# A change to a kernel

A Trainium2 kernel in Tile. Each change is traced through the code before it is run; then its result is given, and at the end why.

## The inputs

The reference program's inputs, by name, type and shape:

~~~text
x: float32 [2, 1024, 256]
ctx_1024: float32 [2, 77, 256]
mask_Bx1xSxS2_bk1: bool [2, 1, 1024, 77]
mask_Bx1xSxS2_ik1: int32 [2, 1, 1024, 77]
mask_BxSxS2_ik1: int32 [2, 1024, 77]
mask_BxS2_bf1: bool [2, 77]
L0_xattn_Wq: float32 [256, 256]
L0_xattn_bq: float32 [256]
L0_xattn_Wk: float32 [256, 256]
L0_xattn_bk: float32 [256]
L0_xattn_Wv: float32 [256, 256]
L0_xattn_bv: float32 [256]
L0_xattn_Wo: float32 [256, 256]
L0_xattn_bo: float32 [256]
L0_ffn_gate_w: float32 [8, 256]
L0_ffn_gate_b: float32 [8]
L0_ffn_expert_w: float32 [8, 256, 256]
L0_ffn_expert_b: float32 [8, 256]
L1_xattn_wq: float32 [256, 256]
L1_xattn_wk: float32 [256, 256]
L1_xattn_wv: float32 [256, 256]
L1_xattn_wo: float32 [256, 256]
L1_xattn_bo: float32 [256]
L1_ffn_rhs: float32 [256, 256]
L2_xattn_gamma: float32 [256]
L2_xattn_beta: float32 [256]
L2_ffn_gate_weight: float32 [8, 256]
L2_ffn_e_score_correction_bias: float32 [8]
L2_ffn_gate_proj: float32 [8, 128, 256]
L2_ffn_up_proj: float32 [8, 128, 256]
L2_ffn_down_proj: float32 [8, 256, 128]
L3_xattn_Wq: float32 [256, 1024]
L3_xattn_Wk: float32 [256, 256]
L3_xattn_Wv: float32 [256, 256]
L3_xattn_Wo: float32 [1024, 256]
L3_xattn_rel_pos_bias: float32 [16, 768]
L3_ffn_router_w: float32 [256, 8]
L3_ffn_router_b: float32 [8]
L3_ffn_w1: float32 [8, 256, 1024]
L3_ffn_b1: float32 [8, 1024]
L3_ffn_w2: float32 [8, 1024, 256]
L3_ffn_b2: float32 [8, 256]
L3_ffn_ow1: float32 [256, 1024]
L3_ffn_ob1: float32 [1024]
L3_ffn_ow2: float32 [1024, 256]
L3_ffn_ob2: float32 [256]
~~~

## The kernel

This version passes the check below. Parts that the changes do not touch are left out, as marked.

~~~python
from contextlib import ExitStack
import concourse.bass as bass
import concourse.tile as tile
from concourse import bass_isa, mybir
from concourse._compat import with_exitstack
F32 = mybir.dt.float32
BF16 = mybir.dt.bfloat16
U8 = mybir.dt.uint8
I32 = mybir.dt.int32
U32 = mybir.dt.uint32
AF = mybir.ActivationFunctionType
ALU = mybir.AluOpType
AX = mybir.AxisListType
PSUM = bass.MemoryType.PSUM
DRAM = bass.MemoryType.DRAM
P = 128
D = 256
KC = D // P
NB, S = 2, 1024
NT = NB * S
G, J = 4, 4
GT = P * J
L = 77
H = 16
HD = 16
E = 8
CAP = 320
HID = 1024
INTER = 128
RELW = S + L - 1
MAXREL = 768
EPS = 1e-5
MASKED = -1e30
MAGIC = 12582912.0
C_ID, C_TRI, C_BLK16, C_BLK64, C_EYE8, C_LT8, C_LT4, C_E320, C_TRASH, C_END = (
    0, 128, 256, 264, 266, 330, 394, 410, 418, 434
)
@with_exitstack
def tile_layers(ctx: ExitStack, tc: tile.TileContext, a: dict, out: bass.AP):
    nc = tc.nc
    cp = ctx.enter_context(tc.tile_pool(name="const", bufs=1))
    xp = ctx.enter_context(tc.tile_pool(name="xs", bufs=1))
    wp = ctx.enter_context(tc.tile_pool(name="w", bufs=6))
    work = ctx.enter_context(tc.tile_pool(name="work", bufs=2))
    st = ctx.enter_context(tc.tile_pool(name="st", bufs=3))
    ps2 = ctx.enter_context(tc.tile_pool(name="ps2", bufs=2, space=PSUM))
    ps1 = ctx.enter_context(tc.tile_pool(name="ps1", bufs=4, space=PSUM))
    dp = ctx.enter_context(tc.tile_pool(name="dram", bufs=1, space=DRAM))
    def pbig(name):
        return ps2.tile([P, 2, 512], F32, tag="p2", name=name)
    def pone(name):
        return ps1.tile([P, 512], F32, tag="p1", name=name)
    cst = cp.tile([P, C_END], F32, name="cst")
    nc.sync.dma_start(cst, a["consts"])
    ident = cst[:, C_ID : C_ID + P]
    xs = []
    for g in range(G):
        xg = xp.tile([P, J, D], F32, name=f"x{g}")
        nc.sync.dma_start(
            xg.rearrange("p j d -> p (j d)"),
            a["x"][g * GT : (g + 1) * GT, :].rearrange("(p j) d -> p (j d)", j=J),
        )
        xs.append(xg)
    ctxT = cp.tile([P, KC, NB, L], F32, name="ctxT")
    nc.sync.dma_start(ctxT, a["ctxT"].rearrange("(c p) b k -> p c b k", p=P))
    ctxn = cp.tile([L, NB, D], F32, name="ctxn")
    nc.sync.dma_start(ctxn, a["ctxn"].rearrange("b k d -> k b d"))
    neghalf = cp.tile([P, J], F32, name="neghalf")
    nc.gpsimd.memset(neghalf, -0.5)
    identb = cp.tile([P, P], BF16, name="identb")
    nc.vector.tensor_copy(identb, ident)
    ones = cp.tile([P, P], F32, name="ones")
    nc.gpsimd.memset(ones, 1.0)
    def rowvec(name, n=D, parts=P):
        t = cp.tile([parts, n], F32, name=f"r_{name}")
        nc.sync.dma_start(t, a[name].partition_broadcast(parts))
        return t
    def weight(shape, name):
        return wp.tile(shape, F32, tag="w", name=name)
    def load_square(dst, name):
        nc.sync.dma_start(dst, a[name].rearrange("(c p) n -> p c n", p=P))
    def layernorm(x, out_tile, name):
        stats = st.tile([P, J, 6], F32, tag="bns", name=f"bns_{name}")
        mv = st.tile([P, J, 2], F32, tag="mv", name=f"mv_{name}")
        rstd = st.tile([P, J], F32, tag="rstd", name=f"rstd_{name}")
        for j in range(J):
            nc.vector.bn_stats(stats[:, j, :], x[:, j, :])
            nc.vector.bn_aggr(mv[:, j, :], stats[:, j, :])
        nc.gpsimd.tensor_scalar(rstd, mv[:, :, 1], EPS, None, ALU.add)
        nc.gpsimd.tensor_tensor(rstd, rstd, neghalf, ALU.pow)
        for j in range(J):
            nc.vector.tensor_scalar(
                out_tile[:, j, :], x[:, j, :], mv[:, j, 0:1], rstd[:, j : j + 1],
                ALU.subtract, ALU.mult,
            )
    def normed(g, name, transposed=True):
        xn = work.tile([P, J, D], F32, tag="xn", name=f"xn_{name}")
        layernorm(xs[g], xn, name)
        if not transposed:
            return xn, None
        xnT = work.tile([P, KC, GT], F32, tag="xnT", name=f"xnT_{name}")
        pt = pbig(f"pxnT_{name}")
        for c in range(KC):
            for j in range(J):
                nc.tensor.transpose(
                    pt[:, c, j * P : (j + 1) * P], xn[:, j, c * P : (c + 1) * P], ident
                )
            if c == 0:
                nc.scalar.copy(xnT[:, c, :], pt[:, c, :])
            else:
                nc.vector.tensor_copy(xnT[:, c, :], pt[:, c, :])
        return xn, xnT
    def small_logits(xnT, w, name):
        pl = pone(f"pl_{name}")[:, : J * E].rearrange("p (j e) -> p j e", e=E)
        for j in range(J):
            for kc in range(KC):
                nc.tensor.matmul(
                    pl[:, j, :], xnT[:, kc, j * P : (j + 1) * P], w[:, kc, :],
                    start=(kc == 0), stop=(kc == KC - 1),
                )
        return pl
    def top_mask(v, n, k, name):
        lt = cst[:, C_LT8 : C_LT8 + 64] if n == 8 else cst[:, C_LT4 : C_LT4 + 16]
        lt = lt.rearrange("p (e i) -> p e i", i=n).unsqueeze(1).to_broadcast([P, J, n, n])
        other = v.unsqueeze(2).to_broadcast([P, J, n, n])
        this = v.unsqueeze(3).to_broadcast([P, J, n, n])
        gt = st.tile([P, J, n, n], F32, tag="tm_gt", name=f"gt_{name}")
        eq = st.tile([P, J, n, n], F32, tag="tm_eq", name=f"eq_{name}")
        rank = st.tile([P, J, n], F32, tag="tm_rank", name=f"rank_{name}")
        for j in range(J):
            nc.vector.tensor_tensor(gt[:, j], other[:, j], this[:, j], ALU.is_gt)
            nc.vector.tensor_tensor(eq[:, j], other[:, j], this[:, j], ALU.is_equal)
            nc.vector.tensor_tensor(eq[:, j], eq[:, j], lt[:, j], ALU.mult)
        nc.vector.tensor_tensor(gt, gt, eq, ALU.add)
        nc.vector.tensor_reduce(rank, gt, AX.X, ALU.add)
        m = st.tile([P, J, n], F32, tag="tm_m", name=f"m_{name}")
        nc.vector.tensor_scalar(m, rank, float(k), None, ALU.is_lt)
        return m
    def bc(v, n):
        return v.unsqueeze(len(v.shape)).to_broadcast([*v.shape, n])
    def load_mask(pool, name):
        t = pool.tile([P, G, J * L], a[name].dtype, name=name)
        nc.sync.dma_start(t, a[name].rearrange("(g p j) k -> p g (j k)", p=P, j=J))
        return t
    def mask_bias(mb, mask, op):
        for g in range(G):
            nc.vector.tensor_scalar(mb[:, g], mask[:, g], 0.0, MASKED, op, ALU.mult)
        return mb.rearrange("p g (j k) -> p g j k", k=L)
    def pipelined(n, *stages):
        for step in range(n + len(stages) - 1):
            for k, stage in enumerate(stages):
                if 0 <= step - k < n:
                    stage(step - k)
    def softmax16(s, scale, name):
        mx = st.tile([P, H], F32, tag="mx", name=f"mx_{name}")
        nc.vector.tensor_reduce(mx, s, AX.X, ALU.max)
        nc.gpsimd.tensor_tensor(s, s, bc(mx, L), ALU.subtract)
        nc.scalar.activation(s, s, AF.Exp, scale=scale)
        sm = st.tile([P, H], F32, tag="sm", name=f"sm_{name}")
        nc.vector.tensor_reduce(sm, s, AX.X, ALU.add)
        nc.vector.reciprocal(sm, sm)
        nc.gpsimd.tensor_tensor(s, s, bc(sm, L), ALU.mult)
    def transposed4(s, pool, name, n):
        pt = pone(f"pPT_{name}")[:L, :]
        for i in range(4):
            nc.tensor.transpose(pt[:, i * P : (i + 1) * P], s[:, i, :], ident)
        t = pool.tile([L, 4, P], F32, tag="PT", name=f"PT_{name}")
        tf = t.rearrange("k i q -> k (i q)")
        if n % 2 == 0:
            nc.scalar.copy(tf, pt)
        else:
            nc.vector.tensor_copy(tf, pt)
        return t
    def attention(lay, wnames, bo, mb, bq=None, bk=None, bv=None):
        w4 = weight([P, 4, KC, D], f"w_{lay}")
        for i, n in enumerate(wnames):
            load_square(w4[:, i], n)
        wq, wk, wv, wo = (w4[:, i] for i in range(4))
        bo_r = rowvec(bo)
        if bq is not None:
            bcol = cp.tile([P, 2, KC], F32, name=f"bcol_{lay}")
            with nc.allow_non_contiguous_dma(reason="two bias vectors by partition"):
                for i, n in enumerate((bq, bk)):
                    nc.sync.dma_start(bcol[:, i, :], a[n].rearrange("(c p) -> p c", p=P))
            bv_r = rowvec(bv, parts=L)
        with tc.tile_pool(name=f"at_{lay}", bufs=2) as ap:
            kblk, vblk = [], []
            for b in range(NB):
                pk = pone(f"pk_{lay}{b}")[:, : KC * L].rearrange("p (c k) -> p c k", k=L)
                for c in range(KC):
                    for kc in range(KC):
# ... lines 192 to 195 left out
                kT = ap.tile([P, KC, L], F32, tag="kT", name=f"kT_{lay}{b}")
# ... lines 197 to 203 left out
                kb = ap.tile([P, KC, E, L], F32, tag="kblk", name=f"kblk_{lay}{b}")
# ... lines 205 to 215 left out
                v = ap.tile([L, KC, 8, HD], F32, tag="v", name=f"v_{lay}{b}")
# ... lines 217 to 221 left out
                vb = ap.tile([L, KC, 8, 8, HD], F32, tag="vblk", name=f"vblk_{lay}{b}")
# ... lines 223 to 230 left out
            def queries(it):
# ... lines 232 to 238 left out
                qT = ap.tile([P, KC, GT], F32, tag="qT", name=f"qT_{lay}{g}")
                for c in range(KC):
# ... lines 241 to 246 left out
                    if bq is not None:
                        nc.scalar.activation(
                            qT[:, c, :], pq, AF.Identity, bias=bcol[:, 0, c : c + 1]
                        )
                    else:
                        nc.scalar.copy(qT[:, c, :], pq)
                qTs[g] = qT
            def scores(it):
                g, j = divmod(it, J)
                n = f"{lay}{g}{j}"
                s = ap.tile([P, H, L], F32, tag="s", name=f"s_{n}", bufs=3)
                for c in range(KC):
                    sc = pbig(f"psc_{n}{c}")
                    for i in range(2):
                        nc.tensor.matmul(
                            sc[:, i, : 4 * L], qTs[g][:, c, j * P : (j + 1) * P],
                            kblk[g // 2][:, c, 4 * i : 4 * i + 4, :].rearrange("p h k -> p (h k)"),
                            start=True, stop=True,
                        )
                    nc.vector.tensor_tensor(
                        s[:, 8 * c : 8 * c + 8, :].rearrange("p (i h) k -> p i h k", h=4),
                        sc[:, :, : 4 * L].rearrange("p i (h k) -> p i h k", k=L),
                        mb[:, g, j, :].unsqueeze(1).unsqueeze(1).to_broadcast([P, 2, 4, L]),
                        ALU.add,
                    )
                softmax16(s, 1.0 / HD**0.5, n)
                ss[it] = s
            def values(it):
                g, j = divmod(it, J)
                n, s = f"{lay}{g}{j}", ss.pop(it)
                pc = pone(f"pc_{n}")[:, : KC * P].rearrange("p (c q) -> p c q", q=P)
                for q4 in range(4):
                    pt = transposed4(s[:, 4 * q4 : 4 * q4 + 4, :], ap, f"{n}{q4}", q4)
                    for i in range(4):
                        c, h = divmod(4 * q4 + i, 8)
                        nc.tensor.matmul(
                            pc[:, c, :], vblk[g // 2][:, c, h].rearrange("k h d -> k (h d)"),
                            pt[:, i, :], start=(h == 0), stop=(h == 7),
                        )
                cT = ap.tile([P, KC, P], F32, tag="cT", name=f"cT_{n}")
                nc.scalar.copy(cT, pc)
                po = pone(f"po_{n}")[:, :D]
                for c in range(KC):
                    nc.tensor.matmul(
                        po, cT[:, c, :], wo[:, c, :], start=(c == 0), stop=(c == KC - 1)
                    )
                nc.vector.tensor_tensor(xs[g][:, j, :], xs[g][:, j, :], po, ALU.add)
            pipelined(G * J, queries, scores, values)
    def layer0_attention():
        attention(
            "a0", ["L0_xattn_Wq", "L0_xattn_Wk", "L0_xattn_Wv", "L0_xattn_Wo"], "L0_xattn_bo",
            mask_bias(mb0, mask0, ALU.not_equal), "L0_xattn_bq", "L0_xattn_bk", "L0_xattn_bv",
        )
    def layer0_ffn():
        ew = []
        for half in range(2):
            t = weight([P, KC, 4, D], f"ew{half}")
            for c in range(KC):
                nc.sync.dma_start(
                    t[:, c],
                    a["L0_ffn_expert_w"][4 * half : 4 * half + 4, c * P : (c + 1) * P, :]
                    .rearrange("e p o -> p e o"),
                )
            ew.append(t.rearrange("p c e o -> p c (e o)"))
        gw = cp.tile([P, KC, E], F32, name="gw0")
        nc.sync.dma_start(gw, a["gate0T"].rearrange("(c p) e -> p c e", p=P))
        gb = rowvec("L0_ffn_gate_b", E)
        eb = cp.tile([E, D], F32, name="eb0")
        nc.sync.dma_start(eb, a["L0_ffn_expert_b"])
        for g in range(G):
            n = f"f0{g}"
            _, xnT = normed(g, n)
            pl = small_logits(xnT, gw, n)
            lg = st.tile([P, J, E], F32, tag="lg", name=f"lg_{n}")
            nc.vector.tensor_tensor(
                lg, pl, gb.unsqueeze(1).to_broadcast([P, J, E]), ALU.add
            )
            keep = top_mask(lg, E, 2, n)
            mx = st.tile([P, J], F32, tag="gmx", name=f"gmx_{n}")
            nc.vector.tensor_reduce(mx, lg, AX.X, ALU.max)
            nc.vector.tensor_tensor(lg, lg, bc(mx, E), ALU.subtract)
            nc.scalar.activation(lg, lg, AF.Exp)
            nc.vector.tensor_tensor(lg, lg, keep, ALU.mult)
            nc.vector.tensor_reduce(mx, lg, AX.X, ALU.add)
            nc.vector.reciprocal(mx, mx)
            gate = st.tile([P, J, E], F32, tag="gate", name=f"gate_{n}")
            nc.vector.tensor_tensor(gate, lg, bc(mx, E), ALU.mult)
            pg = pone(f"pgT_{n}")[:E, :]
            for j in range(J):
                nc.tensor.transpose(pg[:, j * P : (j + 1) * P], gate[:, j, :], ident)
            gT = st.tile([E, J, P], F32, tag="gT", name=f"gT_{n}", bufs=2)
            nc.scalar.copy(gT.rearrange("e j p -> e (j p)"), pg)
            for j in range(J):
                x = xs[g][:, j, :]
                pb = pone(f"pb_{n}{j}")[:, :D]
                nc.tensor.matmul(pb, gT[:, j, :], eb, start=True, stop=True)
                nc.vector.tensor_tensor(x, x, pb, ALU.add)
                for half in range(2):
                    pe = pbig(f"pe_{n}{j}{half}")
                    for i in range(2):
                        for kc in range(KC):
                            nc.tensor.matmul(
                                pe[:, i, :], xnT[:, kc, j * P : (j + 1) * P],
                                ew[half][:, kc, i * 512 : (i + 1) * 512],
                                start=(kc == 0), stop=(kc == KC - 1),
                            )
                    for e in range(4):
                        nc.vector.scalar_tensor_tensor(
                            x, pe[:, e // 2, (e % 2) * D : (e % 2) * D + D],
                            gate[:, j, 4 * half + e : 4 * half + e + 1], x, ALU.mult, ALU.add,
                        )
    def layer1_attention():
        attention(
            "a1", ["L1_xattn_wq", "L1_xattn_wk", "L1_xattn_wv", "L1_xattn_wo"], "L1_xattn_bo",
            mask_bias(mask1.bitcast(F32), mask1, ALU.is_equal),
        )
    def quantize(dst, src, rs, tmp, vector_scale):
        if vector_scale:
            nc.vector.tensor_tensor(tmp, src, rs, ALU.mult)
            nc.vector.tensor_scalar(tmp, tmp, 127.0, -127.0, ALU.min, ALU.max)
            nc.vector.tensor_scalar(tmp, tmp, MAGIC, None, ALU.add)
        else:
            nc.vector.tensor_scalar(tmp, src, rs, 127.0, ALU.mult, ALU.min)
            nc.vector.tensor_scalar(tmp, tmp, -127.0, MAGIC, ALU.max, ALU.add)
        nc.vector.tensor_scalar(dst, tmp, MAGIC, None, ALU.subtract)
    def layer1_ffn():
        with tc.tile_pool(name="q8", bufs=2) as qp:
            rw = weight([P, KC, D], "rhs")
            load_square(rw, "L1_ffn_rhs")
            am = qp.tile([P, KC, D], F32, name="rhs_am", bufs=1)
            nc.gpsimd.partition_all_reduce(
                am.rearrange("p c n -> p (c n)"), rw.rearrange("p c n -> p (c n)"), P,
                bass_isa.ReduceOp.absmax,
            )
            rsc = qp.tile([P, D], F32, name="rhs_scale", bufs=1)
            nc.vector.tensor_tensor(rsc, am[:, 0, :], am[:, 1, :], ALU.max)
            nc.vector.tensor_scalar(rsc, rsc, 1e-12, 1.0 / 127.0, ALU.max, ALU.mult)
            rrs = qp.tile([P, D], F32, name="rhs_rs", bufs=1)
            nc.vector.reciprocal(rrs, rsc)
            rq = qp.tile([P, KC, D], BF16, name="rhs_q", bufs=1)
            quantize(
                rq, rw, rrs.unsqueeze(1).to_broadcast([P, KC, D]), am, True
            )
            for g in range(G):
                n = f"f1{g}"
                xn, _ = normed(g, n, transposed=False)
                lsc = st.tile([P, J], F32, tag="lsc", name=f"lsc_{n}")
                lrs = st.tile([P, J], F32, tag="lrs", name=f"lrs_{n}")
                nc.vector.tensor_reduce(lsc, xn, AX.X, ALU.max, apply_absolute_value=True)
                nc.vector.tensor_scalar(lsc, lsc, 1e-12, 1.0 / 127.0, ALU.max, ALU.mult)
                nc.vector.reciprocal(lrs, lsc)
                lq = qp.tile([P, J, D], BF16, tag="lq", name=f"lq_{n}")
                for j in range(J):
                    quantize(lq[:, j, :], xn[:, j, :], lrs[:, j : j + 1], xn[:, j, :], False)
                lqT = qp.tile([P, KC, J, P], BF16, tag="lqT", name=f"lqT_{n}")
                for c in range(KC):
                    pt = ps1.tile([P, J, P], BF16, tag="p1", name=f"plq_{n}{c}")
                    for j in range(J):
                        nc.tensor.transpose(pt[:, j, :], lq[:, j, c * P : (c + 1) * P], identb)
                    nc.scalar.copy(lqT[:, c], pt)
                for j in range(J):
                    x = xs[g][:, j, :]
                    pa = pone(f"pa_{n}{j}")[:, :D]
                    for kc in range(KC):
# ... lines 411 to 414 left out
                    y = qp.tile([P, D], F32, tag="y8", name=f"y8_{n}{j}")
# ... lines 416 to 419 left out
    def layer2_attention():
        mb = mask_bias(mask2.bitcast(F32), mask2, ALU.is_equal)
        gamma, beta = rowvec("L2_xattn_gamma"), rowvec("L2_xattn_beta")
        with tc.tile_pool(name="a2", bufs=2) as ap:
            ss, sums = {}, {}
            def scores(g):
# ... lines 426 to 437 left out
                s = ap.tile([P, J, L], F32, tag="s2", name=f"s_{n}")
                nc.vector.tensor_tensor(s, sc, mb[:, g], ALU.add)
                mx = st.tile([P, J], F32, tag="mx2", name=f"mx_{n}")
# ... lines 441 to 443 left out
                sm = st.tile([P, J], F32, tag="sm2", name=f"sm_{n}")
# ... lines 445 to 447 left out
            def values(g):
                n, b, sm = f"a2{g}", g // 2, sums.pop(g)
                pt = transposed4(ss.pop(g), ap, n, 0)
                o = ap.tile([P, J, D], F32, tag="o2", name=f"o_{n}")
                for j in range(J):
                    po = pone(f"po_{n}{j}")[:, :D]
                    nc.tensor.matmul(po, pt[:, j, :], ctxn[:, b, :], start=True, stop=True)
                    nc.scalar.activation(o[:, j, :], po, AF.Copy, scale=sm[:, j : j + 1])
                layernorm(o, o, f"{n}o")
                nc.gpsimd.tensor_tensor(
                    o, o, gamma.unsqueeze(1).to_broadcast([P, J, D]), ALU.mult
                )
                nc.gpsimd.tensor_tensor(xs[g], xs[g], o, ALU.add)
            pipelined(G, scores, values)
    def layer2_ffn():
# ... lines 463 to 469 left out
        gw = cp.tile([P, KC, E], F32, name="gw2")
        nc.sync.dma_start(gw, a["router2T"].rearrange("(c p) e -> p c e", p=P))
        gb = rowvec("L2_ffn_e_score_correction_bias", E)
        with tc.tile_pool(name="f2", bufs=2) as fp:
            for g in range(G):
# ... lines 475 to 477 left out
                sc = st.tile([P, J, E], F32, tag="sc", name=f"sc_{n}")
# ... lines 479 to 481 left out
                ch = st.tile([P, J, E], F32, tag="ch", name=f"ch_{n}")
# ... lines 483 to 486 left out
                gs = st.tile([P, J, 4], F32, tag="gs", name=f"gs_{n}")
# ... lines 488 to 491 left out
                cw = st.tile([P, J, E], F32, tag="cw", name=f"cw_{n}")
                nc.vector.tensor_tensor(cw, sc, keep, ALU.mult)
                tot = st.tile([P, J], F32, tag="tot", name=f"tot_{n}")
# ... lines 495 to 498 left out
                hT = fp.tile([P, E, GT], F32, tag="hT", name=f"hT_{n}")
                for e in range(E):
# ... lines 501 to 507 left out
                    sg = fp.tile([P, GT], F32, tag="sg", name=f"sg_{n}{e}")
# ... lines 509 to 527 left out
    KV = 4
    HD3 = 64
    def rope(dst_halves, ps, cos, sin, pool, parts, heads, name):
        t1 = pool.tile([parts, heads, HD3], F32, tag=f"r1_{heads}", name=f"r1_{name}")
        t2 = pool.tile([parts, heads, HD3], F32, tag=f"r2_{heads}", name=f"r2_{name}")
# ... lines 533 to 542 left out
        for dst in dst_halves:
            nc.gpsimd.tensor_tensor(dst, t1, t2, ALU.add)
    def layer3_attention():
# ... lines 546 to 552 left out
        with tc.tile_pool(name="a3", bufs=2) as ap, tc.tile_pool(name="a3c", bufs=1) as c3:
            cs = c3.tile([P, 2, 2, J, HD3], F32, name="cs")
# ... lines 555 to 560 left out
            csk = c3.tile([L, 2, HD3], F32, name="csk")
            nc.sync.dma_start(csk, a["ropek"].rearrange("i k d -> k i d"))
            m3 = c3.tile([P, NB, L], U8, name="m3")
            nc.sync.dma_start(m3, a["mask3"].partition_broadcast(P))
            mb3 = c3.tile([P, NB, L], F32, name="mb3")
            nc.vector.tensor_scalar(mb3, m3, 0.0, MASKED, ALU.is_equal, ALU.mult)
            kblk, vs = [], []
            for b in range(NB):
# ... lines 569 to 574 left out
                kd = c3.tile([L, KV, 2, HD3], F32, tag="kd", name=f"kd{b}")
# ... lines 576 to 585 left out
                kT = c3.tile([P, KV, L], F32, tag="kT3", name=f"kT3{b}")
                nc.scalar.copy(kT, pkT)
                kb = c3.tile([P, KV, 2, L], F32, name=f"kblk3{b}")
# ... lines 589 to 601 left out
                v = c3.tile([L, D], F32, name=f"v3{b}")
# ... lines 603 to 606 left out
            def queries(it):
# ... lines 608 to 611 left out
                rb = ap.tile([P, H, L], F32, tag="rb", name=f"rb_{n}")
# ... lines 613 to 627 left out
                q = ap.tile([P, H, HD3], F32, tag="q3", name=f"q_{n}")
# ... lines 629 to 633 left out
                qT = ap.tile([P, 8, P], F32, tag="qT3", name=f"qT_{n}")
# ... lines 635 to 643 left out
            def scores(it):
                g, j = divmod(it, J)
                n, qT, rb = f"a3{g}{j}", qTs.pop(it), rbs.pop(it)
                s = ap.tile([P, H, L], F32, tag="s3", name=f"s_{n}")
# ... lines 648 to 666 left out
            def values(it):
                g, j = divmod(it, J)
                n, s = f"a3{g}{j}", ss.pop(it)
                pc = pbig(f"pc_{n}").rearrange("p i (c q) -> p (i c) q", q=P)
                for q4 in range(4):
                    pt = transposed4(s[:, 4 * q4 : 4 * q4 + 4, :], ap, f"{n}{q4}", q4)
                    for i in range(4):
                        c, half = divmod(4 * q4 + i, 2)
                        nc.tensor.matmul(
                            pc[half * HD3 : (half + 1) * HD3, c, :],
                            vs[g // 2][:, q4 * HD3 : (q4 + 1) * HD3], pt[:, i, :],
                            start=True, stop=True,
                        )
                cT = ap.tile([P, 8, P], F32, tag="cT3", name=f"cT_{n}")
                nc.scalar.copy(cT[:, 0:4], pc[:, 0:4])
                nc.vector.tensor_copy(cT[:, 4:8], pc[:, 4:8])
                po = pone(f"po_{n}")[:, :D]
                for c in range(8):
                    nc.tensor.matmul(
                        po, cT[:, c, :], wo[:, c, :], start=(c == 0), stop=(c == 7)
                    )
                nc.vector.tensor_tensor(xs[g][:, j, :], xs[g][:, j, :], po, ALU.add)
            pipelined(G * J, queries, scores, values)
    NSLOT = E * CAP
    buf = dp.tile([NSLOT + NT, D], F32, name="buf")
    ybuf = dp.tile([NSLOT, D], F32, name="ybuf")
    def clear_slots():
        zero = cp.tile([P, D], F32, name="zero")
        nc.gpsimd.memset(zero, 0.0)
        nc.sync.dma_start(
            buf[:NSLOT, :].rearrange("(p r) d -> p r d", p=P),
            zero.unsqueeze(1).to_broadcast([P, NSLOT // P, D]),
        )
    def layer3_ffn():
        rw = cp.tile([P, KC, E], F32, name="rw3")
# ... lines 702 to 707 left out
        NH = HID // P
        b1c = cp.tile([P, E + 1, NH], F32, name="b1c")
# ... lines 710 to 715 left out
        carry = cp.tile([P, E], F32, name="carry")
        nc.vector.memset(carry, 0.0)
        valid = cp.tile([P, G, J], F32, name="valid")
        islot = cp.tile([P, 2, G, J], U32, name="islot")
        def relu_bias(dst, src, b1, i):
            if i % 2 == 0:
                nc.scalar.activation(dst, src, AF.Relu, bias=b1)
            else:
                nc.vector.tensor_scalar(dst, src, b1, 0.0, ALU.add, ALU.max)
        with tc.tile_pool(name="f3", bufs=2) as fp:
            for g in range(G):
# ... lines 727 to 729 left out
                lg = st.tile([P, J, E], F32, tag="lg", name=f"lg_{n}")
                nc.vector.tensor_tensor(lg, pl, rb.unsqueeze(1).to_broadcast([P, J, E]), ALU.add)
                hot = top_mask(lg, E, 1, n)
                tot = st.tile([P, E], F32, tag="tot3", name=f"tot_{n}")
# ... lines 734 to 740 left out
                rank = st.tile([P, J, E], F32, tag="rank3", name=f"rank3_{n}")
# ... lines 742 to 747 left out
                r = st.tile([P, J], F32, tag="r3", name=f"r_{n}")
# ... lines 749 to 752 left out
                first = st.tile([P, J], F32, tag="first3", name=f"first_{n}")
# ... lines 754 to 772 left out
                inv = st.tile([P, J], F32, tag="inv3", name=f"inv_{n}")
                nc.vector.tensor_scalar(inv, v, -1.0, 1.0, ALU.mult, ALU.add)
                hT = fp.tile([P, NH, GT], F32, tag="hT3", name=f"hT_{n}")
# ... lines 776 to 783 left out
                for j in range(J):
# ... lines 785 to 791 left out
                    y = fp.tile([P, D], F32, tag="yo3", name=f"yo_{n}{j}")
# ... lines 793 to 796 left out
            R = CAP // 80
            for e in range(E):
# ... lines 799 to 802 left out
                b2 = fp.tile([P, D], F32, tag="b2", name=f"b2_{e}")
                nc.sync.dma_start(b2, a["L3_ffn_b2"][e].partition_broadcast(P))
                xe = fp.tile([80, R, D], F32, tag="xe", name=f"xe_{e}")
# ... lines 806 to 809 left out
                xT = fp.tile([P, KC, CAP], F32, tag="xT3", name=f"xT_{e}")
# ... lines 811 to 818 left out
                hT = fp.tile([P, NH, GT], F32, tag="hT3", name=f"hTe_{e}")
# ... lines 820 to 827 left out
                ye = fp.tile([P, 3, D], F32, tag="ye", name=f"ye_{e}")
                for m in range(3):
                    rows = min(P, CAP - m * P)
                    po = pone(f"poe_{e}{m}")[:rows, :D]
                    for h in range(NH):
# ... lines 833 to 835 left out
                        )
                    nc.vector.tensor_tensor(ye[:rows, m, :], po, b2[:rows], ALU.add)
                y0 = e * CAP
                nc.sync.dma_start(
                    ybuf[y0 : y0 + 2 * P, :].rearrange("(m p) d -> p m d", p=P), ye[:, 0:2, :]
                )
                nc.sync.dma_start(ybuf[y0 + 2 * P : y0 + CAP, :], ye[: CAP - 2 * P, 2, :])
            for g in range(G):
                for j in range(J):
                    x = xs[g][:, j, :]
                    yt = fp.tile([P, D], F32, tag="yt", name=f"yt_{g}{j}", bufs=4)
                    nc.gpsimd.indirect_dma_start(
                        out=yt, out_offset=None, in_=ybuf,
                        in_offset=bass.IndirectOffsetOnAxis(
                            ap=islot[:, 0, g, j : j + 1], axis=0
                        ),
                    )
# ... lines 853 to 855 left out
    with tc.tile_pool(name="masks", bufs=1) as mp:
        mask0, mask1, mask2 = (load_mask(mp, f"mask{i}") for i in range(3))
        mb0 = mp.tile([P, G, J * L], F32, name="mb0")
# ... lines 859 to 867 left out
    for g in range(G):
        nc.sync.dma_start(
            out[g * GT : (g + 1) * GT, :].rearrange("(p j) d -> p (j d)", j=J),
            xs[g].rearrange("p j d -> p (j d)"),
        )
def _constants(np):
    c = np.zeros((P, C_END), np.float32)
    p = np.arange(P)
    c[:, C_ID : C_ID + P] = np.eye(P)
    c[:, C_TRI : C_TRI + P] = p[:, None] < p[None, :]
    c[:, C_BLK16 : C_BLK16 + 8] = p[:, None] // 16 == np.arange(8)
    c[:, C_BLK64 : C_BLK64 + 2] = p[:, None] // 64 == np.arange(2)
    c[:, C_EYE8 : C_EYE8 + 64] = np.eye(8).reshape(-1)
    for at, n in ((C_LT8, 8), (C_LT4, 4)):
        i = np.arange(n)
        c[:, at : at + n * n] = (i[None, :] < i[:, None]).reshape(-1)
    c[:, C_E320 : C_E320 + E] = CAP * np.arange(E)
    token = GT * np.arange(G)[None, :, None] + J * p[:, None, None] + np.arange(J)[None, None, :]
    c[:, C_TRASH : C_TRASH + G * J] = E * CAP + token.reshape(P, G * J)
    return c
def _rope(np):
    inv = 1.0 / np.float32(10000.0) ** (np.arange(0, 64, 2, dtype=np.float32) / np.float32(64))
    f = np.repeat(np.outer(np.arange(S, dtype=np.float32), inv.astype(np.float32)), 2, axis=-1)
    sign = np.where(np.arange(64) < 32, -1.0, 1.0).astype(np.float32)
    return np.stack([np.cos(f), np.sin(f) * sign]).astype(np.float32)
def _laid_out(np, given):
    i = {k: np.asarray(v) for k, v in given.items()}
    o = {k: v for k, v in i.items() if k[0] == "L"}
    o["x"] = i["x"].reshape(NT, D)
    ctx = i["ctx_1024"][:, ::-1]
    o["ctxn"] = ctx
    o["ctxT"] = ctx.transpose(2, 0, 1)
    o["mask0"] = i["mask_Bx1xSxS2_bk1"][..., ::-1].reshape(NT, L)
    o["mask1"] = i["mask_Bx1xSxS2_ik1"][..., ::-1].reshape(NT, L)
    o["mask2"] = i["mask_BxSxS2_ik1"][..., ::-1].reshape(NT, L)
    o["mask3"] = i["mask_BxS2_bf1"][:, ::-1]
    o["gate0T"] = o.pop("L0_ffn_gate_w").T
# ... lines 905 to 908 left out
    rel = o.pop("L3_xattn_rel_pos_bias")
    past = RELW - (L - 1) - MAXREL
    o["relbias"] = np.concatenate(
        [rel[:, L - 1 : 0 : -1], rel, np.repeat(rel[:, -1:], past, axis=1)], axis=1
    )
    rope = _rope(np)
    o["ropeq"] = rope
    o["ropek"] = rope[:, L - 1 :: -1]
    o["consts"] = _constants(np)
    return {k: np.ascontiguousarray(v) for k, v in o.items()}
def kernel(**inputs):
    import numpy as np
    import concourse.bacc as bacc
    from concourse.bass_utils import run_bass_kernel_spmd
    arrays = {f"in_{k}": v for k, v in _laid_out(np, inputs).items()}
    nc = bacc.Bacc("TRN2", target_bir_lowering=False, num_devices=1)
    aps = {
        k[3:]: nc.dram_tensor(k, v.shape, mybir.dt.from_np(v.dtype), kind="ExternalInput").ap()
        for k, v in arrays.items()
    }
    out = nc.dram_tensor("out_x", (NT, D), F32, kind="ExternalOutput").ap()
    with tile.TileContext(nc) as tc:
        tile_layers(tc, aps, out)
    r = run_bass_kernel_spmd(nc, [arrays], core_ids=[0])
    return r.results[0]["out_x"].reshape(NB, S, D)
~~~

## The check

Each version is built for the chip and then run in the instruction-level simulator with its race detector on. The run must end, and the outputs must be finite and agree with the reference within bounds. A version can fail by a data race, a semaphore race, a deadlock, NaN or inf, wrong values, a read of memory that it has not written, or a refusal by the build. The simulator fills memory that was never written with NaN and refuses most reads of bytes that still belong to an earlier tile. Tile gives a tile its slot at its first write; tiles of one tag take their slots in the order in which the code first writes them, while other ready work may be reordered; a deadlock over slots is found when the kernel is built.

## Change 1, to the kernel above

~~~diff
--- before.py
+++ after.py
@@ -32,9 +32,10 @@
 EPS = 1e-5
 MASKED = -1e30
 MAGIC = 12582912.0
-C_ID, C_TRI, C_BLK16, C_BLK64, C_EYE8, C_LT8, C_LT4, C_E320, C_TRASH, C_END = (
-    0, 128, 256, 264, 266, 330, 394, 410, 418, 434
+C_ID, C_TRI, C_BLK16, C_BLK64, C_EYE8, C_LT8, C_LT4, C_E320, C_TRASH, C_E2048, C_TILE, C_END = (
+    0, 128, 256, 264, 266, 330, 394, 410, 418, 434, 442, 482
 )
+NTILE = 2 * NT // P + E
 @with_exitstack
 def tile_layers(ctx: ExitStack, tc: tile.TileContext, a: dict, out: bass.AP):
     nc = tc.nc
@@ -71,6 +72,8 @@
     nc.vector.tensor_copy(identb, ident)
     ones = cp.tile([P, P], F32, name="ones")
     nc.gpsimd.memset(ones, 1.0)
+    onesb = cp.tile([P, P], BF16, name="onesb")
+    nc.gpsimd.memset(onesb, 1.0)
     def rowvec(name, n=D, parts=P):
         t = cp.tile([parts, n], F32, name=f"r_{name}")
         nc.sync.dma_start(t, a[name].partition_broadcast(parts))
@@ -119,7 +122,7 @@
                     start=(kc == 0), stop=(kc == KC - 1),
                 )
         return pl
-    def top_mask(v, n, k, name):
+    def ranks(v, n, name):
         lt = cst[:, C_LT8 : C_LT8 + 64] if n == 8 else cst[:, C_LT4 : C_LT4 + 16]
         lt = lt.rearrange("p (e i) -> p e i", i=n).unsqueeze(1).to_broadcast([P, J, n, n])
         other = v.unsqueeze(2).to_broadcast([P, J, n, n])
@@ -133,9 +136,161 @@
             nc.vector.tensor_tensor(eq[:, j], eq[:, j], lt[:, j], ALU.mult)
         nc.vector.tensor_tensor(gt, gt, eq, ALU.add)
         nc.vector.tensor_reduce(rank, gt, AX.X, ALU.add)
+        return rank
+    def top_mask(v, n, k, name):
         m = st.tile([P, J, n], F32, tag="tm_m", name=f"m_{name}")
-        nc.vector.tensor_scalar(m, rank, float(k), None, ALU.is_lt)
+        nc.vector.tensor_scalar(m, ranks(v, n, name), float(k), None, ALU.is_lt)
         return m
+    rows = dp.tile([E * NT, D], F32, name="rows")
+    zeros = cp.tile([P, 4 * D], F32, name="zeros")
+    nc.gpsimd.memset(zeros, 0.0)
+    for e in range(E):
+        nc.scalar.dma_start(
+            rows[e * NT : (e + 1) * NT, :].rearrange("(p i j) d -> p i (j d)", p=P, j=4),
+            zeros.unsqueeze(1).to_broadcast([P, NT // P // 4, 4 * D]),
+        )
+    class Dispatch:
+        def __init__(self, lay):
+            self.lay = lay
+            self.rows = rows
+            self.answers = dp.tile([NTILE * P, D], F32, name=f"answers_{lay}")
+            self.carry = cp.tile([P, E], F32, name=f"carry_{lay}")
+            nc.vector.memset(self.carry, 0.0)
+            self.hot = cp.tile([P, 2, G, J, E], F32, name=f"hot_{lay}")
+            self.rank = cp.tile([P, 2, G, J], F32, name=f"rank_{lay}")
+            self.gate = cp.tile([P, 2, G, J], F32, name=f"gate_{lay}")
+            self.at = cp.tile([P, 2, G, J], U32, name=f"at_{lay}")
+        def send(self, g, rank8, xn):
+            n = f"{self.lay}{g}"
+            hot = self.hot
+            for i in range(2):
+                nc.vector.tensor_scalar(hot[:, i, g], rank8, float(i), None, ALU.is_equal)
+            both = st.tile([P, J, E], F32, tag="both", name=f"both_{n}")
+            nc.vector.tensor_tensor(both, hot[:, 0, g], hot[:, 1, g], ALU.add)
+            tot = st.tile([P, E], F32, tag="totd", name=f"tot_{n}")
+            nc.vector.tensor_reduce(tot, both.rearrange("p j e -> p e j"), AX.X, ALU.add)
+            pr = pone(f"pr_{n}")[:, :E]
+            nc.tensor.matmul(pr, cst[:, C_TRI : C_TRI + P], tot, start=True, stop=False)
+            nc.tensor.matmul(pr, ones, self.carry, start=False, stop=True)
+            nc.vector.tensor_tensor(self.carry, self.carry, tot, ALU.add)
+            before = st.tile([P, J, E], F32, tag="before", name=f"before_{n}")
+            nc.vector.tensor_copy(before[:, 0, :], pr)
+            for j in range(1, J):
+                nc.vector.tensor_tensor(
+                    before[:, j, :], before[:, j - 1, :], both[:, j - 1, :], ALU.add
+                )
+            sel = st.tile([P, 2, J, E], F32, tag="sel", name=f"sel_{n}")
+            base = st.tile([P, 2, J], F32, tag="base", name=f"base_{n}")
+            nc.vector.tensor_tensor(
+                sel, hot[:, :, g],
+                before.unsqueeze(1).to_broadcast([P, 2, J, E]), ALU.mult,
+            )
+            nc.vector.tensor_reduce(self.rank[:, :, g], sel, AX.X, ALU.add)
+            nc.vector.tensor_tensor(
+                sel, hot[:, :, g],
+                cst[:, C_E2048 : C_E2048 + E].unsqueeze(1).unsqueeze(1)
+                .to_broadcast([P, 2, J, E]), ALU.mult,
+            )
+            nc.vector.tensor_reduce(base, sel, AX.X, ALU.add)
+            to = st.tile([P, 2, J], U32, tag="to", name=f"to_{n}")
+            nc.vector.tensor_tensor(to, base, self.rank[:, :, g], ALU.add)
+            for j in range(J):
+                for i in range(2):
+                    nc.gpsimd.indirect_dma_start(
+                        out=self.rows,
+                        out_offset=bass.IndirectOffsetOnAxis(ap=to[:, i, j : j + 1], axis=0),
+                        in_=xn[:, j, :], in_offset=None,
+                    )
+        def plan(self, scale):
+            n = self.lay
+            pc = pone(f"pcnt_{n}")[:, :E]
+            nc.tensor.matmul(pc, ones, self.carry, start=True, stop=True)
+            nt = st.tile([P, E], F32, tag="nt", name=f"nt_{n}")
+            nc.vector.tensor_scalar(nt, pc, 1.0 / P, 63.5 / P, ALU.mult, ALU.add)
+            nc.vector.tensor_scalar(nt, nt, MAGIC, MAGIC, ALU.add, ALU.subtract)
+            lt = cst[:, C_LT8 : C_LT8 + 64].rearrange("p (e i) -> p e i", i=E)
+            pre = st.tile([P, E, E], F32, tag="pre", name=f"pre_{n}")
+            nc.vector.tensor_tensor(pre, lt, nt.unsqueeze(1).to_broadcast([P, E, E]), ALU.mult)
+            first = cp.tile([P, E], F32, name=f"first_{n}")
+            nc.vector.tensor_reduce(first, pre, AX.X, ALU.add)
+            last = st.tile([P, E], F32, tag="last", name=f"last_{n}")
+            nc.vector.tensor_tensor(last, first, nt, ALU.add)
+            tile_ = cst[:1, C_TILE : C_TILE + NTILE]
+            past = st.tile([1, NTILE, E], F32, tag="past", name=f"past_{n}")
+            nc.vector.tensor_tensor(
+                past, tile_.unsqueeze(2).to_broadcast([1, NTILE, E]),
+                last[:1].unsqueeze(1).to_broadcast([1, NTILE, E]), ALU.is_ge,
+            )
+            ex = st.tile([1, NTILE], F32, tag="ex", name=f"ex_{n}")
+            nc.vector.tensor_reduce(ex, past, AX.X, ALU.add)
+            nc.vector.tensor_tensor(
+                past, past, nt[:1].unsqueeze(1).to_broadcast([1, NTILE, E]), ALU.mult
+            )
+            row = st.tile([1, NTILE], F32, tag="row", name=f"row_{n}")
+            nc.vector.tensor_reduce(row, past, AX.X, ALU.add)
+            nc.vector.tensor_tensor(row, tile_, row, ALU.subtract)
+            nc.vector.tensor_scalar(ex, ex, float(E - 1), None, ALU.min)
+            nc.vector.tensor_scalar(row, row, float(P), None, ALU.mult)
+            nc.vector.tensor_scalar(row, row, float(NT - P), 0.0, ALU.min, ALU.max)
+            nc.vector.scalar_tensor_tensor(row, ex, float(NT), row, ALU.mult, ALU.add)
+            tab = cp.tile([1, 2, NTILE], I32, name=f"tab_{n}")
+            nc.vector.tensor_scalar(tab[:, 0], ex, float(scale), None, ALU.mult)
+            nc.vector.tensor_copy(tab[:, 1], row)
+            for i in range(2):
+                sel = st.tile([P, G * J, E], F32, tag="sel2", name=f"sel2_{n}{i}")
+                nc.vector.tensor_tensor(
+                    sel, self.hot[:, i].rearrange("p g j e -> p (g j) e"),
+                    first.unsqueeze(1).to_broadcast([P, G * J, E]), ALU.mult,
+                )
+                at = st.tile([P, G * J], F32, tag="atf", name=f"atf_{n}{i}")
+                nc.vector.tensor_reduce(at, sel, AX.X, ALU.add)
+                nc.vector.scalar_tensor_tensor(
+                    self.at[:, i].rearrange("p g j -> p (g j)"), at, float(P),
+                    self.rank[:, i].rearrange("p g j -> p (g j)"), ALU.mult, ALU.add,
+                )
+            self.tab = tab
+            self.scale = scale
+        def values(self, what, t0, n, engine):
+            top = self.scale * (E - 1) if what == 0 else E * NT - P
+            return nc.values_load_multi_w_load_instructions(
+                self.tab[0:1, what, t0 : t0 + n], engines=[engine], min_val=0, max_val=top,
+                skip_runtime_bounds_check_because="clamped when the table is made",
+            )[1]
+        def receive(self, g, pool):
+            for j in range(J):
+                x = xs[g][:, j, :]
+                for i in range(2):
+                    y = pool.tile([P, D], F32, tag="yback", name=f"yb_{self.lay}{g}{j}{i}", bufs=8)
+                    nc.gpsimd.indirect_dma_start(
+                        out=y, out_offset=None, in_=self.answers,
+                        in_offset=bass.IndirectOffsetOnAxis(
+                            ap=self.at[:, i, g, j : j + 1], axis=0
+                        ),
+                    )
+                    nc.vector.scalar_tensor_tensor(
+                        x, y, self.gate[:, i, g, j : j + 1], x, ALU.mult, ALU.add
+                    )
+        def run(self, pool, compute, scale):
+            lay = self.lay
+            self.plan(scale)
+            B = 8
+            for t0 in range(0, NTILE, B):
+                at = self.values(1, t0, B, mybir.EngineType.SP)
+                ex = self.values(0, t0, B, mybir.EngineType.PE)
+                for i in range(B):
+                    t = t0 + i
+                    xe = pool.tile([P, D], F32, tag="xe", name=f"xe_{lay}{t}", bufs=4)
+                    nc.sync.dma_start(xe, self.rows[bass.ds(at[i], P), :])
+                    px = pone(f"px_{lay}{t}")[:, : KC * P].rearrange("p (c q) -> p c q", q=P)
+                    for c in range(KC):
+                        nc.tensor.transpose(px[:, c, :], xe[:, c * P : (c + 1) * P], ident)
+                    xT = pool.tile([P, KC, P], F32, tag="xT", name=f"xT_{lay}{t}", bufs=3)
+                    nc.scalar.copy(xT, px)
+                    y = pool.tile([P, D], F32, tag="ye", name=f"ye_{lay}{t}", bufs=4)
+                    compute(t, xT, ex[i], y)
+                    nc.sync.dma_start(self.answers[t * P : (t + 1) * P, :], y)
+            for g in range(G):
+                self.receive(g, pool)
     def bc(v, n):
         return v.unsqueeze(len(v.shape)).to_broadcast([*v.shape, n])
     def load_mask(pool, name):
@@ -297,64 +452,75 @@
             "a0", ["L0_xattn_Wq", "L0_xattn_Wk", "L0_xattn_Wv", "L0_xattn_Wo"], "L0_xattn_bo",
             mask_bias(mb0, mask0, ALU.not_equal), "L0_xattn_bq", "L0_xattn_bk", "L0_xattn_bv",
         )
+    def bf16_thirds(dst, src, parts, pool, name):
+        n = src.shape[1]
+        part = pool.tile([3, n], BF16, tag="third", name=f"third_{name}")
+        rest = pool.tile([3, n], F32, tag="rest", name=f"rest_{name}")
+        acc = pool.tile([3, n], F32, tag="acc3", name=f"acc3_{name}")
+        nc.vector.tensor_copy(rest, src)
+        for i in range(3):
+            nc.vector.tensor_copy(part, rest)
+            nc.vector.tensor_tensor(rest, rest, part, ALU.subtract)
+            if i == 0:
+                nc.vector.tensor_scalar(acc, part, ident[:3, :1], None, ALU.mult)
+            else:
+                nc.vector.scalar_tensor_tensor(
+                    acc, part, ident[:3, i : i + 1], acc, ALU.mult, ALU.add
+                )
+        nc.vector.tensor_copy(dst, acc)
     def layer0_ffn():
         ew = []
-        for half in range(2):
-            t = weight([P, KC, 4, D], f"ew{half}")
-            for c in range(KC):
-                nc.sync.dma_start(
-                    t[:, c],
-                    a["L0_ffn_expert_w"][4 * half : 4 * half + 4, c * P : (c + 1) * P, :]
-                    .rearrange("e p o -> p e o"),
-                )
-            ew.append(t.rearrange("p c e o -> p c (e o)"))
+        for c in range(KC):
+            t = weight([P, E, D], f"ew{c}")
+            nc.sync.dma_start(
+                t, a["L0_ffn_expert_w"][:, c * P : (c + 1) * P, :].rearrange("e p o -> p e o")
+            )
+            ew.append(t.rearrange("p e o -> p (e o)"))
         gw = cp.tile([P, KC, E], F32, name="gw0")
         nc.sync.dma_start(gw, a["gate0T"].rearrange("(c p) e -> p c e", p=P))
         gb = rowvec("L0_ffn_gate_b", E)
-        eb = cp.tile([E, D], F32, name="eb0")
-        nc.sync.dma_start(eb, a["L0_ffn_expert_b"])
+        d = Dispatch("f0")
+        ebs = cp.tile([3, E * D], BF16, name="ebs0")
+        with tc.tile_pool(name="eb0", bufs=1) as bp:
+            eb = bp.tile([3, E * D], F32, name="eb0")
+            nc.sync.dma_start(
+                eb, a["L0_ffn_expert_b"].rearrange("e o -> (e o)").partition_broadcast(3)
+            )
+            bf16_thirds(ebs, eb, 3, bp, "eb0")
         for g in range(G):
             n = f"f0{g}"
-            _, xnT = normed(g, n)
+            xn, xnT = normed(g, n)
             pl = small_logits(xnT, gw, n)
             lg = st.tile([P, J, E], F32, tag="lg", name=f"lg_{n}")
             nc.vector.tensor_tensor(
                 lg, pl, gb.unsqueeze(1).to_broadcast([P, J, E]), ALU.add
             )
-            keep = top_mask(lg, E, 2, n)
-            mx = st.tile([P, J], F32, tag="gmx", name=f"gmx_{n}")
-            nc.vector.tensor_reduce(mx, lg, AX.X, ALU.max)
-            nc.vector.tensor_tensor(lg, lg, bc(mx, E), ALU.subtract)
-            nc.scalar.activation(lg, lg, AF.Exp)
-            nc.vector.tensor_tensor(lg, lg, keep, ALU.mult)
-            nc.vector.tensor_reduce(mx, lg, AX.X, ALU.add)
-            nc.vector.reciprocal(mx, mx)
-            gate = st.tile([P, J, E], F32, tag="gate", name=f"gate_{n}")
-            nc.vector.tensor_tensor(gate, lg, bc(mx, E), ALU.mult)
-            pg = pone(f"pgT_{n}")[:E, :]
-            for j in range(J):
-                nc.tensor.transpose(pg[:, j * P : (j + 1) * P], gate[:, j, :], ident)
-            gT = st.tile([E, J, P], F32, tag="gT", name=f"gT_{n}", bufs=2)
-            nc.scalar.copy(gT.rearrange("e j p -> e (j p)"), pg)
-            for j in range(J):
-                x = xs[g][:, j, :]
-                pb = pone(f"pb_{n}{j}")[:, :D]
-                nc.tensor.matmul(pb, gT[:, j, :], eb, start=True, stop=True)
-                nc.vector.tensor_tensor(x, x, pb, ALU.add)
-                for half in range(2):
-                    pe = pbig(f"pe_{n}{j}{half}")
-                    for i in range(2):
-                        for kc in range(KC):
-                            nc.tensor.matmul(
-                                pe[:, i, :], xnT[:, kc, j * P : (j + 1) * P],
-                                ew[half][:, kc, i * 512 : (i + 1) * 512],
-                                start=(kc == 0), stop=(kc == KC - 1),
-                            )
-                    for e in range(4):
-                        nc.vector.scalar_tensor_tensor(
-                            x, pe[:, e // 2, (e % 2) * D : (e % 2) * D + D],
-                            gate[:, j, 4 * half + e : 4 * half + e + 1], x, ALU.mult, ALU.add,
-                        )
+            d.send(g, ranks(lg, E, n), xn)
+            sel = st.tile([P, 2, J, E], F32, tag="gsel", name=f"gsel_{n}")
+            v = st.tile([P, 2, J], F32, tag="gval", name=f"gval_{n}")
+            nc.vector.tensor_tensor(
+                sel, d.hot[:, :, g], lg.unsqueeze(1).to_broadcast([P, 2, J, E]), ALU.mult
+            )
+            nc.vector.tensor_reduce(v, sel, AX.X, ALU.add)
+            nc.vector.tensor_tensor(v[:, 1], v[:, 1], v[:, 0], ALU.subtract)
+            ex = st.tile([P, J], F32, tag="gex", name=f"gex_{n}")
+            nc.scalar.activation(ex, v[:, 1], AF.Exp)
+            one = st.tile([P, J], F32, tag="gone", name=f"gone_{n}")
+            nc.vector.tensor_scalar(one, ex, 1.0, None, ALU.add)
+            nc.vector.reciprocal(d.gate[:, 0, g], one)
+            nc.vector.tensor_tensor(d.gate[:, 1, g], ex, d.gate[:, 0, g], ALU.mult)
+        with tc.tile_pool(name="f0", bufs=2) as fp:
+            def compute(t, xT, ex, y):
+                po = pone(f"po_f0{t}")[:, :D]
+                for c in range(KC):
+                    nc.tensor.matmul(
+                        po, xT[:, c, :], ew[c][:, bass.ds(ex, D)], start=(c == 0), stop=False
+                    )
+                nc.tensor.matmul(
+                    po, onesb[:3, :], ebs[:, bass.ds(ex, D)], start=False, stop=True
+                )
+                nc.vector.tensor_copy(y, po)
+            d.run(fp, compute, D)
     def layer1_attention():
         attention(
             "a1", ["L1_xattn_wq", "L1_xattn_wk", "L1_xattn_wv", "L1_xattn_wo"], "L1_xattn_bo",
@@ -884,6 +1050,8 @@
     c[:, C_E320 : C_E320 + E] = CAP * np.arange(E)
     token = GT * np.arange(G)[None, :, None] + J * p[:, None, None] + np.arange(J)[None, None, :]
     c[:, C_TRASH : C_TRASH + G * J] = E * CAP + token.reshape(P, G * J)
+    c[:, C_E2048 : C_E2048 + E] = NT * np.arange(E)
+    c[:, C_TILE : C_TILE + NTILE] = np.arange(NTILE)
     return c
 def _rope(np):
     inv = 1.0 / np.float32(10000.0) ** (np.arange(0, 64, 2, dtype=np.float32) / np.float32(64))
~~~

### Trace

1. The diff, hunk by hunk.
 - Constants: `C_E2048` = 434..442 and `C_TILE` = 442..482 are added, and `NTILE = 2 * NT // P + E` = 40.
 - `onesb` [128,128] BF16 is added in `cp`.
 - `top_mask` is split into `ranks` and a comparison; tags `tm_*` stay.
 - DRAM `rows` [16384,256] and SBUF `zeros` [128,1024] are added, with eight zeroing DMAs on the scalar queue.
 - `Dispatch` adds DRAM `answers_f0` [5120,256], `cp` tiles `hot`, `rank`, `gate`, `at`, `carry`, `first`, `tab`, new `st` tags, scatters, gathers and runtime offsets on SP and PE.
 - `bf16_thirds` is added (tags `third`, `rest`, `acc3`).
 - `layer0_ffn` loads weights by `c` and runs 40 tiles; the dense loop, `gT`, `gmx` and `gate` tags go.
 - `_constants` fills the two new column ranges.

2. Constant widths. `C_TILE + NTILE` = 442 + 40 = 482 = `C_END`, and 434 + 8 = 442. `cst` is [P, C_END], and the host array has the same width. Every column that `send` or `plan` reads is filled.

3. Does `ranks` still serve the old callers? It returns `rank` [P,J,n], and `top_mask` compares that with `k`. The `m` tile is named earlier but first written after `ranks` has finished; the slot comes at that write. For n = 8 all ranks 0..7 are distinct because `lt` breaks ties, so each of `hot[:,0]` and `hot[:,1]` holds exactly one 1 per token.

4. Zeroing. Per e, `"(p i j) d -> p i (j d)"` with 2048 rows gives p=128, i=4, j=4, hence [128,4,1024], against `to_broadcast([P, NT // P // 4, 4 * D])` = [128,4,1024]. The eight DMAs cover 16384 rows. Could a scatter land before a zero write? They sit on different queues, and the Trainium skill's DMA page says queue order would not order them anyway. `rows` is a pool tile, however, so its write-after-write pairs receive semaphores from Tile. This order is closed by the tile's tracked history.

5. Slots in `send`. For g=0, `carry` is zero from the memset, so `pr` holds the counts on lower partitions. `C_TRI` is p<q, and the second matmul adds all partitions' carry. The update of `carry` follows the matmul that reads it, a tracked write-after-read. `before[:,0]` copies `pr`; j=1..3 add `both[:, j-1]`. For g=3 the carry holds three groups. Ranks within an expert are therefore unique across g, p, j, from 0 to count-1, at most 2047.

6. `to` = 2048·e + rank, at most 16383, exact in fp32, and U32 on output. The page warns that a destination index repeated in one DMA loses data; step 5 makes each of the 128 indices distinct. Offset AP `to[:, i, j : j + 1]` is [128,1], and the source `xn[:, j, :]` is [128,256]. `xn` has two slots; the next group's write into a slot waits for the scatter's release.

7. `plan`, rounding. Is `nt` a ceiling? count/128 + 63.5/128: count 0 gives 0.496 to 0, 1 gives 0.504 to 1, 128 gives 1.496 to 1, 129 gives 1.504 to 2. These are multiples of 1/256, exact. `MAGIC` add then subtract share one instruction; the Vector page gives an fp32 ALU per slice, so the add itself rounds to an integer. The count matmul sums small integers.

8. Tile table. `lt` is i<e, so `first[e]` sums earlier `nt`. `past[t,e]` is t ≥ `last[e]`; its sum is the expert of tile t. Take counts of 512 each: `nt`=4, total 32. Tile 0: ex 0, row 0. Tile 17: ex 4, row (17-16)·128 = 128, plus 4·2048. Tile 39: ex 8 is clamped to 7, row (39-32)·128 = 896, plus 7·2048. Reads stay within `E * NT - P`, thanks to the min with `NT - P`. With any counts the tiles needed are at most 32 + 8 = 40, and an expert's last row start is at most 1920.

9. Is an empty expert skipped properly? With `nt`=0, `last[e]` equals `last[e-1]`, so `past` passes both together. Yes.

10. Runtime values. `tab` is [1,2,40] I32 and fully written: `tab[:,0]` = ex·256 up to 1792, `tab[:,1]` = row. Batches t0 = 0, 8, ..., 32 read eight entries each for SP and PE. `self.scale` is set in `plan` before `values` uses it. On SP `bass.ds(at[i], P)` addresses `rows`; on PE `bass.ds(ex, D)` reaches 1792+256 = 2048, the width of `ew[c]` and `ebs`. Each value is used by the engine that loaded it. Register pressure cannot be counted from the code.

11. The 40 tiles. `xe` has 4 slots, `xT` 3, `ye` 4, `pone` 4 banks. Trip 0: load, two transposes into 256 columns of one bank, a copy to `xT`, three matmuls into `po`, a copy to `y`, a store. Trip 4 reuses `xe` slot 0 after trip 0's transposes; trip 3 reuses `xT` slot 0 after trip 0's matmuls. Two `p1` tiles per trip with 4 buffers wait only on earlier trips, so no cycle arises. Could a load on SP block a store it depends on? The load of trip 4 needs only trip 0's transposes, not its store. No.

12. Could `xe` read unwritten or stale rows? Padding rows are the zeros of step 4, real rows come from the scatters, and both precede the read of tile `rows` through its dependencies. The padding yields the bias, finite and never gathered.

13. Accumulation. `po`: c=0 `start=True`, c=1 neither, then the BF16 matmul with `stop=True`. K=3 operands `onesb[:3,:]` and `ebs` both start at partition 0. One group per bank, so the PSUM page's `has_written` trap, where another group's `first_mm` clears bits, does not arise.

14. `bf16_thirds`. All three rows of `eb` equal the bias. i=0 writes `acc` as part·ident[:,0]; i=1, 2 add the next residual into rows 1 and 2. `acc` is written before it is read, and each row holds a BF16-exact number, so the cast loses nothing. Summing three rows restores the bias to nearly fp32. The closed `eb0` pool's bytes pass to `f0` after their tracked releases.

15. Weights. `ew[c]` is e·256 + o, matching `scale` = D. Size 2048·4 = 8 KiB equals the old slot; two `w` slots as before.

16. Gates. `v` picks the top two logits; g0 = 1/(1+exp(v1-v0)), g1 = exp(v1-v0)·g0. This equals the removed masked softmax, and the bias now rides inside each answer with gates summing to 1.

17. Return. `at` = first·128 + rank falls in tile first + rank//128. `answers` is written for all 40·128 rows before the gathers, a tracked tile again. `yback` has 8 slots. `x` was read by `normed` earlier.

18. Engine legality. GpSimd touches no PSUM in the new code; each Vector operation has at most one PSUM input; DMAs use SBUF and DRAM only. New `st` tags and const tiles add roughly 20 KiB, partly repaid by `gT` and the other removed tags. The total cannot be formed with layer 3 left out.

19. Weighing. No step ends in a fault. The riskiest access is the dynamic read `self.rows[bass.ds(at[i], P), :]`, closed by the clamp `float(NT - P), 0.0, ALU.min, ALU.max` and by Tile's ordering on `rows`. Residual doubt lies in SBUF space and register allocation. The forecast is that the version passes.

Verdict before the run: it passes the check (chance of passing: 73 in 100).

### Result

The version passed the check.

## Why change 1 passed

A near version produced NaN or inf:

~~~text
NonfiniteError: rows_f0_1426 has 15616 nan elements, 47.65625%
~~~

From that version to this one:

~~~diff
--- before.py
+++ after.py
@@ -142,8 +142,16 @@
         nc.vector.tensor_scalar(m, ranks(v, n, name), float(k), None, ALU.is_lt)
         return m
+    rows = dp.tile([E * NT, D], F32, name="rows")
+    zeros = cp.tile([P, 4 * D], F32, name="zeros")
+    nc.gpsimd.memset(zeros, 0.0)
+    for e in range(E):
+        nc.scalar.dma_start(
+            rows[e * NT : (e + 1) * NT, :].rearrange("(p i j) d -> p i (j d)", p=P, j=4),
+            zeros.unsqueeze(1).to_broadcast([P, NT // P // 4, 4 * D]),
+        )
     class Dispatch:
         def __init__(self, lay):
             self.lay = lay
-            self.rows = dp.tile([E * NT, D], F32, name=f"rows_{lay}")
+            self.rows = rows
             self.answers = dp.tile([NTILE * P, D], F32, name=f"answers_{lay}")
             self.carry = cp.tile([P, E], F32, name=f"carry_{lay}")
~~~

The easiest place to break is the padding of each expert's last tile. `nt` rounds counts up to whole 128-row tiles, and `run` loads all 128 rows with `nc.sync.dma_start(xe, self.rows[bass.ds(at[i], P), :])`, while `send` scatters only routed tokens. Any other row in that window, including the spare tiles of the 40, must be written by something else.

In this version the scalar-queue loop filling `rows[e * NT : (e + 1) * NT, :]` from `zeros` covers 8 × 2048 = 16384 rows, all of `rows`. The scatters and loads name the same tile, so Tile can order them after it. A padding row then gives only the bias, and `at` gathers only real ranks.

The near version lacks that fill. Its message counts 15616 NaN elements at 47.65625%, so the flagged block has 32768 elements, or 128 × 256, one tile's load. 15616 / 256 = 61 whole rows, which fits 67 written rows and 61 unwritten ones. The message names `rows_f0_1426` but no instruction; that the load of `xe` tripped it is likely.

The deciding rule comes from the stated check: never-written memory holds NaN. What a chip would hold in those rows was not run.

The trace in hindsight. Step 12 decided it, with step 4's count of the zeroing: padding rows are zeros, written before the tile read.

Step 19 is incomplete in saying the dynamic read is "closed by the clamp" together with "Tile's ordering on `rows`": it leaves out the zero fill that step 12 had named. The near version's shown differences leave the clamp and the use of a pool tile alone, yet it failed; the zero fill closes the read. The clamp only bounds the address.

The other numbers recount correctly: 40 tiles, 482 columns, 16383 as the largest index, 1920 as the largest start. The pass settles step 18's unformed SBUF total and step 10's register doubt for the build. Step 18 rested on left-out lines.

To carry over. When a dense computation becomes scatter, fixed-size tile loads and gather, count the rows a tile loads against the rows scattered, and find the line that writes the padding before the first load.
